# A change to a kernel

A Trainium2 kernel in Tile. Each change is traced through the code before it is run; then its result is given, and at the end why.

## The inputs

The reference program's inputs, by name, type and shape:

~~~text
x: float32 [32, 256, 256]
ctx_1024: float32 [32, 256, 256]
mask_1x1xSxS2_ik0: int32 [1, 1, 256, 256]
L0_attn_Wqa: float32 [256, 64]
L0_attn_Wqb: float32 [64, 256]
L0_attn_Wkva: float32 [256, 32]
L0_attn_Wkvb: float32 [32, 128]
L0_attn_Wout: float32 [256, 256]
L0_attn_bout: float32 [256]
L0_xattn_wq: float32 [256, 256]
L0_xattn_bq: float32 [256]
L0_xattn_wk: float32 [256, 256]
L0_xattn_bk: float32 [256]
L0_xattn_wv: float32 [256, 256]
L0_xattn_bv: float32 [256]
L0_xattn_wo: float32 [256, 256]
L0_xattn_bo: float32 [256]
L0_ffn_w1: float32 [1024, 256]
L0_ffn_b1: float32 [1024]
L0_ffn_w2: float32 [256, 1024]
L0_ffn_b2: float32 [256]
~~~

## The kernel

This version passes the check below.

~~~python
from contextlib import ExitStack
import numpy as np
import concourse.bass as bass
import concourse.tile as tile
from concourse import mybir
from concourse.masks import make_identity
from concourse._compat import with_exitstack
F32 = mybir.dt.float32
F32R = mybir.dt.float32r
BF16 = mybir.dt.bfloat16
F16 = mybir.dt.float16
F8 = mybir.dt.float8e4
I32 = mybir.dt.int32
AF = mybir.ActivationFunctionType
ALU = mybir.AluOpType
AX = mybir.AxisListType
PSUM = bass.MemoryType.PSUM
B, S, E = 32, 256, 256
H, KVH, D = 16, 4, 16
QL, KVL, FF = 64, 32, 1024
P = 128
G = 4
HB = 32
TOK = 2 * S
NI = B * S // TOK
NT = TOK // P
EC = E // P
FC = FF // P
SCALE = D ** -0.5
NEG_CAUSAL = -1.0e30
NEG_MASK = -float(2 ** 32)
LOWEST = -3.0e38
EPS = 1e-5
@with_exitstack
def decoder_layer(
    ctx: ExitStack,
    tc: tile.TileContext,
    x, ctxT, mask,
    w_a, w_q, w_k, w_v, w_out, b_out,
    x_wq, x_bq, x_wk, x_bk, x_wv, x_bv, x_wo, x_bo,
    f_w1, f_b1, f_w2, f_b2,
    cossin, ones2, low, sel,
    out,
):
    nc = tc.nc
    const = ctx.enter_context(tc.tile_pool(name="const", bufs=1))
    act = ctx.enter_context(tc.tile_pool(name="act", bufs=2))
    sm = ctx.enter_context(tc.tile_pool(name="sm", bufs=2))
    p_sc = ctx.enter_context(tc.tile_pool(name="p_sc", bufs=3, space=PSUM))
    p_mm = ctx.enter_context(tc.tile_pool(name="p_mm", bufs=2, space=PSUM))
    def mm_bank(name):
        return p_mm.tile([P, 512], F32, tag="mm", name=name)
    def two_banks(name):
        return p_sc.tile([P, 2, 512], F32, tag="sc", name=name)
    def fetch(t, src):
        nc.sync.dma_start(out=t, in_=src)
        return t
    def load(name, src):
        return fetch(const.tile(list(src.shape), src.dtype, name=name), src)
    def load_x(i):
        xt = act.tile([P, NT, E], F32, tag="x", name=f"x_{i}", bufs=5)
        return fetch(xt, x[i * TOK : (i + 1) * TOK, :].rearrange("(t p) e -> p t e", p=P))
    def load_ctx(i):
        ct = act.tile([P, EC, TOK], F32, tag="ctxT", name=f"ctxT_{i}", bufs=1)
        return fetch(ct, ctxT[:, i * TOK : (i + 1) * TOK].rearrange("(c p) t -> p c t", p=P))
    half = const.tile([P, NT], F32, name="half")
    nc.vector.memset(half, -0.5)
    ident = const.tile([P, P], F32, name="ident")
    make_identity(nc, ident)
    first = load_x(0)
    wa_sb = load("wa_sb", w_a)
    bout_sb = load("bout_sb", b_out)
    wk_f = fetch(sm.tile([P, 2, E], F32, tag="hl", name="wk_f"), w_k)
    wq_f = fetch(sm.tile([P, 2, E], F32, tag="hl", name="wq_f"), w_q)
    cs_sb = load("cs_sb", cossin)
    wv_f = fetch(sm.tile([P, KVH * D], F32, tag="ms", name="wv_f"), w_v)
    low_sb = load("low_sb", low)
    ones2_f = fetch(sm.tile([P, P], F32, tag="ms", name="ones2_f"), ones2)
    sel_f = fetch(act.tile([4 * H, 4, P], F32, tag="oT", name="sel_f"), sel)
    wk_s = const.tile([P, 2, E], F32R, name="wk_s")
    wq_s = [const.tile([P, 2, E], F32R, name=f"wq_{h}") for h in "hl"]
    wv_s = const.tile([P, KVH * D], F32R, name="wv_s")
    ones2_sb = const.tile([P, P], F32R, name="ones2_sb")
    sel_sb = const.tile([4 * H, 4, P], F32R, name="sel_sb")
    causal_qk = const.tile([P, 2, S], BF16, name="causal_qk")
    ident_h = const.tile([P, P], BF16, name="ident_h")
    mb_qk = const.tile([P, 2, S], BF16, name="mb_qk")
    mb_kq = const.tile([P, 2, S], BF16, name="mb_kq")
    keep = const.tile([P, S], F32, name="keep")
    w2_q = const.tile([P, FC, E], F8, name="w2_q")
    b2_q = const.tile([P, E], F16, name="b2_q")
    def latent_weights():
        nc.scalar.copy(wq_s[0], wq_f)
        nc.gpsimd.tensor_tensor(wq_s[1], wq_f, wq_s[0].bitcast(F32), ALU.subtract)
        for w, f in ((wk_s, wk_f), (wv_s, wv_f)):
            hi = sm.tile(list(f.shape), F32R, tag="t", name="hi_w")
            nc.scalar.copy(hi, f)
            nc.vector.scalar_tensor_tensor(w, hi.bitcast(F32), low_sb, f, ALU.mult, ALU.add)
    def score_constants():
        nc.vector.tensor_copy(ones2_sb, ones2_f)
        nc.gpsimd.tensor_copy(sel_sb, sel_f)
        tri_f = sm.tile([P, 2, S], F32, tag="t", name="tri_f")
        nc.gpsimd.memset(tri_f, 0.0)
        for c in range(2):
            nc.gpsimd.affine_select(
                out=tri_f[:, c, :], in_=tri_f[:, c, :], compare_op=ALU.is_ge, fill=NEG_CAUSAL,
                base=c * P, pattern=[[-1, S]], channel_multiplier=1,
            )
        nc.vector.tensor_copy(causal_qk, tri_f)
    def striped(name, shape, n, column):
        tiles = []
        for i in range(n):
            t = const.tile(shape, F32, name=f"{name}_{i}")
            nc.gpsimd.memset(t, 0.0)
            if column is not None:
                nc.gpsimd.memset(t[:, :, :, column : column + 1], 1.0)
            tiles.append(t)
        return tiles
    maxima = striped("maxima", [P, 2, 4, HB], 3, None)
    v_self = striped("v_self", [P, NT, KVH, HB], 1, 1)[0]
    v_cross = striped("v_cross", [P, NT, H, HB], 1, 1)[0]
    mask_t = act.tile([P, 2, 2, S], F32, tag="xn", name="mask_t")
    mask_sb = mask_t[:, 0].bitcast(I32)
    w2_f = [
        act.tile([P, FC // 2, E], F32, tag=tag, name=f"w2_f{h}", bufs=1)
        for h, tag in enumerate(("hq", "xnF"))
    ]
    b2_f = sm.tile([P, E], F32, tag="y16", name="b2_f")
    later = {}
    for name, src in (
        ("xwk", x_wk), ("xbk", x_bk), ("xwv", x_wv), ("xbv", x_bv), ("wout", w_out),
        ("xwq", x_wq), ("xbq", x_bq), ("xwo", x_wo), ("xbo", x_bo), ("w1", f_w1), ("b1", f_b1),
    ):
        later[name] = (const.tile(list(src.shape), src.dtype, name=f"{name}_sb"), src)
    xwk_sb, xbk_sb, xwv_sb, xbv_sb, wout_sb, xwq_sb, xbq_sb, xwo_sb, xbo_sb, w1_sb, b1_sb = (
        t for t, _ in later.values()
    )
    def fetch_later(*names):
        for n in names:
            fetch(*later[n])
    def fetch_mask():
        fetch(mask_sb, mask.rearrange("(c p) k -> p c k", p=P))
    def fetch_w2(h):
        fetch(w2_f[h], f_w2[:, h * FC // 2 : (h + 1) * FC // 2, :])
        if h == 1:
            fetch(b2_f, f_b2)
    def cross_mask():
        nc.vector.tensor_copy(ident_h, ident)
        masked = mask_t[:, 1]
        nc.vector.tensor_scalar(masked, mask_sb, 0.0, None, ALU.is_equal)
        allm = sm.tile([P, 2], F32, tag="ve", name="allm")
        nc.vector.tensor_reduce(allm, masked, AX.X, ALU.min)
        keep_c = sm.tile([P, 2], F32, tag="ve", name="keep_c")
        nc.vector.tensor_scalar(keep_c, allm, -1.0, 1.0, ALU.mult, ALU.add)
        keep_t = act.tile([P, 3, P], F32, tag="oT", name="keep_t")
        nc.vector.memset(keep_t[:, 2], 1.0)
        for c in range(2):
            nc.vector.tensor_scalar(
                masked[:, c, :], masked[:, c, :], keep_c[:, c : c + 1], NEG_MASK,
                ALU.mult, ALU.mult,
            )
            nc.vector.tensor_scalar(
                keep_t[:, c], keep_t[:, 2], keep_c[:, c : c + 1], None, ALU.mult
            )
        nc.vector.tensor_copy(mb_qk, masked)
        return masked, keep_t
    def cross_mask_rows(masked):
        ps = mm_bank("ps_mb")
        for kc in range(2):
            for qc in range(2):
                nc.tensor.transpose(
                    ps[:, kc * S + qc * P : kc * S + (qc + 1) * P],
                    masked[:, qc, kc * P : (kc + 1) * P], ident,
                )
        nc.vector.tensor_copy(mb_kq.rearrange("p c q -> p (c q)"), ps)
    def kept_rows(keep_t):
        ps = mm_bank("ps_keep")
        for c in range(2):
            nc.tensor.matmul(
                ps[:, c * P : (c + 1) * P], keep_t[:, c], ident, start=True, stop=True
            )
        nc.vector.tensor_copy(keep, ps[:, :S])
    def quantized(h):
        nc.vector.tensor_copy(
            w2_q[:, h * FC // 2 : (h + 1) * FC // 2, :], w2_f[h], saturate=False
        )
        if h == 1:
            nc.vector.tensor_copy(b2_q, b2_f)
    class Norm:
        def __init__(self, xin, name):
            self.x, self.name = xin, name
            self.stats = sm.tile([P, NT, 6], F32, tag="stats", name=f"stats_{name}")
            self.mv = sm.tile([P, NT, 2], F32, tag="mv", name=f"mv_{name}")
            self.ve = sm.tile([P, NT], F32, tag="ve", name=f"ve_{name}")
            self.rstd = sm.tile([P, NT], F32, tag="rstd", name=f"rstd_{name}")
            self.xn = act.tile([P, NT, E], F32, tag="xn", name=f"xn_{name}")
        def moments(self, t2):
            two = slice(2 * t2, 2 * t2 + 2)
            for t in range(2 * t2, 2 * t2 + 2):
                nc.vector.bn_stats(self.stats[:, t, :], self.x[:, t, :])
                nc.vector.bn_aggr(self.mv[:, t, :], self.stats[:, t, :])
            nc.gpsimd.tensor_scalar(self.ve[:, two], self.mv[:, two, 1], EPS, None, ALU.add)
            nc.gpsimd.tensor_tensor(self.rstd[:, two], self.ve[:, two], half[:, two], ALU.pow)
        def scaled(self, t2, row):
            two = slice(2 * t2, 2 * t2 + 2)
            for t in range(2 * t2, 2 * t2 + 2):
                nc.vector.tensor_scalar(
                    self.xn[:, t, :], self.x[:, t, :], self.mv[:, t, 0:1],
                    self.rstd[:, t : t + 1], ALU.subtract, ALU.mult,
                )
            if row is not None:
                nc.gpsimd.tensor_tensor(
                    self.x[:, two, :], self.x[:, two, :],
                    row.unsqueeze(1).to_broadcast([P, 2, E]), ALU.add,
                )
    def transposed(xn, xnT, c, name):
        ps = mm_bank(f"ps_T_{name}_{c}")
        for t in range(NT):
            nc.tensor.transpose(ps[:, t * P : (t + 1) * P], xn[:, t, c * P : (c + 1) * P], ident)
        nc.scalar.copy(xnT[:, c, :], ps)
    def spread(job, t, part, e):
        queue = nc.scalar if job.first and e == 1 else nc.sync
        queue.dma_start(out=t, in_=part[e * 64 : (e + 1) * 64])
    def queries(job, c, hl):
        for e in range(2):
            g = 2 * c + e
            t = act.tile([P, TOK], F32R, tag=f"q{g}{job.set}", name=f"q{g}_{job.name}", bufs=1)
            rows = t.bitcast(F32).rearrange("(r s) t -> s r t", s=2)
            for s in range(2):
                spread(job, rows[s], hl[:, s, :].bitcast(F32), e)
            job.q[g] = t
    def keys(job, c, hl):
        for e in range(2):
            g = 2 * c + e
            t = act.tile([P, 2, TOK], F32R, tag=f"k{g}{job.set}", name=f"k{g}_{job.name}", bufs=1)
            rows = t.bitcast(F32).rearrange("(r s) h t -> s r h t", s=2)
            for s in range(2):
                spread(job, rows[s], hl.bitcast(F32), e)
            job.k[g] = [t[:, h, :] for h in range(2)]
    def halves(name):
        return sm.tile([P, 2, TOK], F32R, tag="hl", name=f"hl_{name}")
    def split(name, r):
        hl = halves(name)
        nc.scalar.copy(hl[:, 0, :], r)
        nc.gpsimd.tensor_tensor(hl[:, 1, :], r, hl[:, 0, :].bitcast(F32), ALU.subtract)
        return hl
    def rope(name, parts, a, b, r):
        ps = mm_bank(f"ps_r_{name}")
        for m in range(2):
            for n, w in enumerate(parts):
                nc.tensor.matmul(
                    ps[:, m * S : (m + 1) * S], w[:, m, :], a[:, b * S : (b + 1) * S],
                    start=(n == 0), stop=(n == len(parts) - 1),
                )
        t = sm.tile([P, 2, S], F32, tag="t", name=f"t_{name}")
        nc.vector.tensor_tensor(t, ps.rearrange("p (m s) -> p m s", m=2), cs_sb, ALU.mult)
        nc.gpsimd.tensor_tensor(r[:, b * S : (b + 1) * S], t[:, 0, :], t[:, 1, :], ALU.add)
    def dense_pair(ps, t2, lhs, w, chunks):
        for t in range(2):
            for c in range(chunks):
                o = (2 * t2 + t) * P
                nc.tensor.matmul(
                    ps[:, t * E : (t + 1) * E], lhs[:, c, o : o + P], w[:, c, :],
                    start=(c == 0), stop=(c == chunks - 1),
                )
    class Job:
        def __init__(self, name, n, causal):
            self.name, self.set, self.causal, self.first = name, n % 2, causal, n == 0
            self.q, self.k = {}, {}
            self.num = {}
            self.mx, self.nmT, self.wT = {}, {}, {}
    units = [(g, b) for g in range(G) for b in range(2)]
    turn = [0]
    def row_max(job, u):
        g, b = units[u]
        mx = maxima[turn[0] % len(maxima)]
        turn[0] += 1
        pts = [two_banks(f"s1_{job.name}_{u}_{hp}") for hp in range(2)]
        for c in range(2):
            w = (c + 1) * P if job.causal else S
            for n, k_ in enumerate(job.k[g]):
                for j in range(4):
                    r = j * HB
                    nc.tensor.matmul(
                        pts[j // 2][:, j % 2, c * S : c * S + w],
                        job.q[g][r : r + HB, b * S + c * P : b * S + (c + 1) * P],
                        k_[r : r + HB, b * S : b * S + w],
                        start=(c == 0 and n == 0), stop=(c == 1 and n == 1),
                    )
        m = sm.tile([P, 2, 4], F32, tag="m", name=f"m_{job.name}_{u}")
        for j in range(4):
            for c in range(2):
                w = (c + 1) * P if job.causal else S
                ms = sm.tile([P, S], F32, tag="ms", name=f"ms_{job.name}_{u}_{j}_{c}")
                nc.vector.tensor_tensor_reduce(
                    ms[:, :w], pts[j // 2][:, j % 2, c * S : c * S + w],
                    (causal_qk if job.causal else mb_qk)[:, c, :w],
                    1.0, LOWEST, ALU.add, ALU.max, m[:, c, j : j + 1],
                )
        nc.vector.tensor_scalar(mx.bitcast(F32R)[:, :, :, 0], m, -1.0, None, ALU.mult)
        nc.vector.scalar_tensor_tensor(
            mx[:, :, :, 1], m, -1.0, mx[:, :, :, 0], ALU.mult, ALU.subtract
        )
        job.mx[u] = mx
    def max_rows(job, u):
        mx = job.mx.pop(u)
        ps = mm_bank(f"ps_max_{job.name}_{u}")
        for c in range(2):
            nc.tensor.transpose(
                ps[:, c * P : (c + 1) * P], mx[:, c].rearrange("p j r -> p (j r)"), ident
            )
        nmT = sm.tile([P, S], F32R, tag="nmT", name=f"nmT_{job.name}_{u}")
        nc.scalar.copy(nmT, ps[:, :S])
        job.nmT[u] = nmT
    def weigh(job, u):
        g, b = units[u]
        nmT = job.nmT.pop(u)
        pts = [two_banks(f"s2_{job.name}_{u}_{hp}") for hp in range(2)]
        for c in range(2):
            q0 = c * P if job.causal else 0
            kc = slice(b * S + c * P, b * S + (c + 1) * P)
            for n in range(3):
                for j in range(4):
                    r = j * HB
                    nc.tensor.matmul(
                        pts[j // 2][:, j % 2, c * S : c * S + S - q0],
                        job.k[g][n][r : r + HB, kc] if n < 2 else ones2_sb[r : r + HB, :],
                        job.q[g][r : r + HB, b * S + q0 : (b + 1) * S]
                        if n < 2 else nmT[r : r + HB, q0:S],
                        start=(c == 0 and n == 0), stop=(job.causal and c == 1 and n == 2),
                    )
        n = S + P if job.causal else 2 * S
        job.wT[u] = []
        for hp, pt in enumerate(pts):
            if not job.causal:
                for jj in range(2):
                    nc.tensor.matmul(
                        pt[:, jj, :], ident_h, mb_kq.rearrange("p c x -> p (c x)"),
                        start=False, stop=True,
                    )
            wT = sm.tile([P, 2, 2 * S], F32, tag=f"wT{hp}", name=f"wT_{job.name}_{u}_{hp}")
            nc.scalar.activation(wT[:, :, :n], pt[:, :, :n], AF.Exp, scale=SCALE)
            if job.causal:
                for jj in range(2):
                    o = wT[:, jj, :].rearrange("p (c x) -> p c x", c=4)[:, ::2, :]
                    nc.gpsimd.affine_select(
                        out=o, in_=o, compare_op=ALU.is_ge, fill=0.0, base=0,
                        pattern=[[0, 2], [1, P]], channel_multiplier=-1,
                    )
            job.wT[u].append(wT)
    def values(job, u):
        g, b = units[u]
        av = mm_bank(f"av_{job.name}_{u}")
        wTs = job.wT.pop(u)
        for c in range(2):
            q0 = c * P if job.causal else 0
            for j in range(4):
                head = g if job.causal else 4 * g + j
                nc.tensor.matmul(
                    av[j * HB : (j + 1) * HB, q0:S],
                    job.v[:, 2 * b + c, head, :],
                    wTs[j // 2][:, j % 2, c * S : c * S + S - q0],
                    start=(c == 0), stop=(c == 1),
                )
        if b == 0:
            job.num[g] = sm.tile([P, TOK], F32, tag="num", name=f"num_{job.name}_{g}", bufs=3)
        nc.scalar.copy(job.num[g][:, b * S : (b + 1) * S], av[:, :S])
        if b == 1:
            gather(job, g, job.num.pop(g))
    def gather(job, g, num):
        if g == 0:
            job.oT = act.tile([P, EC, TOK], F32, tag="oT", name=f"oT_{job.name}")
            job.den = sm.tile([2 * H, S], F32, tag="den", name=f"den_{job.name}")
        for b in range(2):
            nc.sync.dma_start(
                out=job.den[b * H + 4 * g : b * H + 4 * g + 4, :],
                in_=num[1::HB, b * S : (b + 1) * S],
            )
        nc.sync.dma_start(
            out=job.oT[g % 2 * 64 : g % 2 * 64 + 64, g // 2, :],
            in_=num.rearrange("(r s) t -> s r t", s=2)[0],
        )
    def invert(job):
        job.rec_f = sm.tile([2 * H, S], F32, tag="rec", name=f"rec_{job.name}", bufs=1)
        nc.vector.reciprocal(job.rec_f, job.den)
        job.rec = sm.tile([4 * H, S], F32R, tag="rechl", name=f"rechl_{job.name}", bufs=1)
        nc.scalar.copy(job.rec[: 2 * H], job.rec_f)
    def lower(job):
        hi = job.rec[: 2 * H].bitcast(F32)
        nc.vector.tensor_tensor(job.rec[2 * H :], job.rec_f, hi, ALU.subtract)
    def divide(job, c):
        ps = mm_bank(f"ps_d_{job.name}_{c}")
        for b in range(2):
            nc.tensor.matmul(
                ps[:, b * S : (b + 1) * S], sel_sb[:, 2 * c + b, :], job.rec,
                start=True, stop=True,
            )
        nc.vector.tensor_tensor(job.oT[:, c, :], ps, job.oT[:, c, :], ALU.mult)
    jobs, steps = [], []
    order = [("a", 0), ("a", 1)]
    for i in range(NI - 2):
        order += [("x", i), ("a", i + 2)]
    order += [("x", NI - 2), ("x", NI - 1)]
    where = {}
    for n, (kind, i) in enumerate(order):
        job = Job(f"{kind}{i}", n, kind == "a")
        where[kind, i] = (8 * n, job)
        steps += [(job, u) for u in range(8)]
    places = {}
    def at(pos, fn):
        places.setdefault(round(2 * pos), []).append(fn)
    def entries(i):
        s0, ja = where["a", i]
        c0, jx = where["x", i]
        st = {}
        tight = i in (0, NI - 1)
        def load():
            st["x"] = first if i == 0 else load_x(i)
        def ln(name, t2, pos, gap):
            def moments():
                if t2 == 0:
                    st["norm"] = Norm(st["x"], f"{name}{i}")
                st["norm"].moments(t2)
            def scaled():
                st["norm"].scaled(t2, {"a": bout_sb, "x": xbo_sb, "f": None}[name])
                if t2 == 1:
                    tag = "xnF" if name == "f" else "xnT"
                    st["xnT"] = act.tile([P, EC, TOK], F32, tag=tag, name=f"xnT_{name}{i}", bufs=1)
            at(pos, moments)
            at(pos + gap, scaled)
        def tr(name, c):
            return lambda: transposed(st["norm"].xn, st["xnT"], c, f"{name}{i}")
        def lat():
            ps = mm_bank(f"ps_lat_{i}")
            for c in range(EC):
                nc.tensor.matmul(
                    ps[: QL + KVL, :], wa_sb[:, c, :], st["xnT"][:, c, :],
                    start=(c == 0), stop=(c == EC - 1),
                )
            hl = halves(f"lat_{i}")
            n = QL + KVL
            nc.scalar.copy(hl[:n, 0, :], ps[:n])
            nc.vector.tensor_tensor(hl[:n, 1, :], ps[:n], hl[:n, 0, :].bitcast(F32), ALU.subtract)
            hl = hl.bitcast(F32)
            st["lq"] = sm.tile([P, TOK], F32R, tag="lq", name=f"lq_{i}", bufs=1)
            st["lk"] = sm.tile([P, TOK], F32R, tag="lk", name=f"lk_{i}", bufs=1)
            for s in range(4):
                nc.sync.dma_start(
                    out=st["lk"].bitcast(F32)[s * KVL : (s + 1) * KVL], in_=hl[QL:n, s % 2, :]
                )
            for s in range(2):
                nc.sync.dma_start(
                    out=st["lq"].bitcast(F32)[s * QL : (s + 1) * QL], in_=hl[:QL, s, :]
                )
        def rotated(kind, c, b):
            def run():
                if b == 0:
                    st["r"] = sm.tile([P, TOK], F32, tag="r", name=f"r{kind}_{i}_{c}")
                parts = [w[:, :, c * P : (c + 1) * P] for w in (wq_s if kind == "q" else [wk_s])]
                rope(f"{kind}{i}_{c}_{b}", parts, st["l" + kind], b, st["r"])
                if b == 1:
                    (keys if kind == "k" else queries)(ja, c, split(f"{kind}{i}_{c}", st["r"]))
            return run
        def value():
            ja.v = v_self
            ps = mm_bank(f"ps_v_{i}")
            for t in range(NT):
                nc.tensor.matmul(
                    ps[:, t * KVH * D : (t + 1) * KVH * D],
                    st["lk"][:, t * P : (t + 1) * P], wv_s, start=True, stop=True,
                )
            nc.scalar.copy(
                ja.v[:, :, :, 0::2],
                ps[:, : NT * KVH * D].rearrange("p (t h d) -> p t h d", t=NT, h=KVH),
            )
        def out_proj(job, w, t2):
            def run():
                ps = mm_bank(f"ps_o_{job.name}_{t2}")
                dense_pair(ps, t2, job.oT, w, EC)
                y = st["x"][:, 2 * t2 : 2 * t2 + 2, :].rearrange("p t e -> p (t e)")
                nc.vector.tensor_tensor(y, ps, y, ALU.add)
            return run
        def ctx_in():
            st["ctx"] = load_ctx(i)
        def xkey(c):
            def run():
                ps = mm_bank(f"ps_xk_{i}_{c}")
                for k in range(EC):
                    nc.tensor.matmul(
                        ps, xwk_sb[:, k, c * P : (c + 1) * P], st["ctx"][:, k, :],
                        start=(k == 0), stop=(k == EC - 1),
                    )
                hl = halves(f"xk{i}_{c}")
                b = xbk_sb[:, c : c + 1]
                nc.scalar.activation(hl[:, 0, :], ps, AF.Identity, bias=b)
                nc.vector.scalar_tensor_tensor(
                    hl[:, 1, :], ps, b, hl[:, 0, :].bitcast(F32), ALU.add, ALU.subtract
                )
                keys(jx, c, hl)
            return run
        def xvalue(t2):
            def run():
                jx.v = v_cross
                ps = mm_bank(f"ps_xv_{i}_{t2}")
                dense_pair(ps, t2, st["ctx"], xwv_sb, EC)
                for t in range(2):
                    nc.vector.tensor_tensor(
                        jx.v[:, 2 * t2 + t, :, 0::2],
                        ps[:, t * E : (t + 1) * E].rearrange("p (h d) -> p h d", h=H),
                        xbv_sb.rearrange("p (h d) -> p h d", h=H), ALU.add,
                    )
            return run
        def xquery(c):
            def run():
                ps = mm_bank(f"ps_xq_{i}_{c}")
                for k in range(EC):
                    nc.tensor.matmul(
                        ps, xwq_sb[:, k, c * P : (c + 1) * P], st["xnT"][:, k, :],
                        start=(k == 0), stop=(k == EC - 1),
                    )
                r = sm.tile([P, TOK], F32, tag="r", name=f"rx_{i}_{c}")
                nc.vector.scalar_tensor_tensor(
                    r.rearrange("p (b s) -> p b s", b=2),
                    ps.rearrange("p (b s) -> p b s", b=2), xbq_sb[:, c : c + 1],
                    keep.unsqueeze(1).to_broadcast([P, 2, S]), ALU.add, ALU.mult,
                )
                queries(jx, c, split(f"xq{i}_{c}", r))
            return run
        def hidden(f):
            def run():
                if f == 0:
                    st["hq"] = act.tile([P, FC, TOK], F8, tag="hq", name=f"hq_{i}", bufs=1)
                ps = mm_bank(f"ps_h_{i}_{f}")
                for c in range(EC):
                    nc.tensor.matmul(
                        ps, w1_sb[:, c, f * P : (f + 1) * P], st["xnT"][:, c, :],
                        start=(c == 0), stop=(c == EC - 1),
                    )
                nc.scalar.activation(
                    st["hq"][:, f, :], ps, AF.Relu, bias=b1_sb[:, f : f + 1], saturate=False
                )
            return run
        def final(t2):
            def run():
                ps = mm_bank(f"ps_y_{i}_{t2}")
                dense_pair(ps, t2, st["hq"], w2_q, FC)
                y16 = sm.tile([P, 2, E], F16, tag="y16", name=f"y16_{i}_{t2}")
                nc.vector.tensor_tensor(
                    y16, ps.rearrange("p (t e) -> p t e", t=2),
                    b2_q.unsqueeze(1).to_broadcast([P, 2, E]), ALU.add,
                )
                y = st["x"][:, 2 * t2 : 2 * t2 + 2, :]
                nc.gpsimd.tensor_tensor(y, y, y16, ALU.add)
                o = i * TOK + 2 * t2 * P
                nc.sync.dma_start(
                    out=out[o : o + 2 * P, :].rearrange("(t p) e -> p t e", p=P), in_=y
                )
            return run
        if i == 0:
            p = dict(load=-16, ln=-11, tr=-9, lat=-8, k0=-7, q0=-6, k1=0, q1=1, v=2)
        elif i == 1:
            p = dict(load=-9, ln=-8, tr=-5.5, lat=-5, k0=-4, q0=-3, k1=-2, q1=-1, v=2.5)
        else:
            p = dict(load=-16, ln=-11, tr=-9, lat=-8, k0=-7, q0=-6, k1=-5, q1=-4, v=-3)
        at(s0 + p["load"], load)
        for c in range(EC):
            ln("a", c, s0 + p["ln"] + c / 2, 1)
            at(s0 + p["tr"] + c / 2, tr("a", c))
            for b in range(2):
                for kind in "kq":
                    at(s0 + p[f"{kind}{c}"] + b / 2, rotated(kind, c, b))
        at(s0 + p["lat"], lat)
        at(s0 + p["v"], value)
        o = s0 + (12.5 if tight else 14)
        at(o - (1 if tight else 2), lambda: invert(ja))
        at(o - (0.5 if tight else 1.5), lambda: lower(ja))
        for t2 in range(2):
            at(o - 0.5 if tight else o - 1 + t2 / 2, lambda c=t2: divide(ja, c))
            at(o + t2 / 2, out_proj(ja, wout_sb, t2))
            ln("x", t2, o + t2 / 2, 0.5 if tight else 1)
        q = o + 2.5 if tight else c0 - 6.5
        for c in range(EC):
            at(o + 2 - tight / 2 + c / 2, tr("x", c))
            at(q + c / 2, xquery(c))
            at(c0 - 5.5 + c / 2, xkey(c))
            at(c0 + 2.5 if i == NI - 1 else c0 - 4.5 + c / 2, xvalue(c))
        at(c0 - 10, ctx_in)
        late = i >= NI - 2
        spots = (17.5, 18.5, 19.5, 20.5, 21.5, 23, 23.5, 25)
        if late:
            spots = [17 + f / 2 for f in range(FC)]
        at(c0 + 12, lambda: invert(jx))
        at(c0 + 12.5, lambda: lower(jx))
        for t2 in range(2):
            at(c0 + 13 + t2 / 2, lambda c=t2: divide(jx, c))
            at(c0 + 14 + t2 / 2, out_proj(jx, xwo_sb, t2))
            ln("f", t2, c0 + 14 + t2 / 2, 1)
            at(c0 + 16 + t2 / 2, tr("f", t2))
            at(c0 + (21 if late else 28.5) + t2 / 2, final(t2))
        for f, p in enumerate(spots):
            at(c0 + p, hidden(f))
    for i in range(NI):
        entries(i)
    at(-8, latent_weights)
    at(-5, score_constants)
    at(-1, fetch_mask)
    at(0.5, lambda: fetch_later("xwk", "xbk", "xwv", "xbv"))
    at(2.5, lambda: fetch_later("wout", "xwq", "xbq", "xwo", "xbo"))
    for h in range(2):
        at(4 + h, lambda h=h: fetch_w2(h))
    at(6, lambda: fetch_later("w1", "b1"))
    found = []
    at(4, lambda: found.extend(cross_mask()))
    at(5, lambda: cross_mask_rows(found[0]))
    at(5.5, lambda: kept_rows(found[1]))
    for h in range(2):
        at(7.5 + h, lambda h=h: quantized(h))
    ctx.enter_context(tc.manual_schedule(engines={mybir.EngineType.PE, mybir.EngineType.SP}))
    n = len(steps)
    for p in range(min(places), max(places) + 1):
        s, b = p // 2, p % 2
        got = lambda lag: steps[s - lag] if s >= 0 and 0 <= s - lag < n else None
        if b == 0:
            if got(0):
                row_max(*got(0))
            if got(1):
                max_rows(*got(1))
        else:
            if got(2):
                weigh(*got(2))
            if got(3):
                values(*got(3))
        for fn in places.get(p, []):
            fn()
def _column(b):
    return np.ascontiguousarray(b.reshape(-1, P).T)
def _chunks(w):
    return np.ascontiguousarray(w.reshape(-1, P, w.shape[1]).transpose(1, 0, 2))
def _swap(w):
    return w.reshape(w.shape[0], -1, 2)[:, :, ::-1].reshape(w.shape)
def _both(w):
    return np.ascontiguousarray(np.stack([w, _swap(w)], axis=1))
def _constants():
    inv = (np.float32(1.0) / np.float32(10000.0) ** (np.arange(0, D, 2, dtype=np.float32) / np.float32(D))).astype(np.float32)
    f = np.outer(np.arange(S, dtype=np.float32), inv).astype(np.float32)
    cs = np.zeros((P // D, D, 2, S), np.float32)
    c, s = np.cos(f).T, np.sin(f).T
    cs[:, 0::2, 0], cs[:, 1::2, 0] = c, c
    cs[:, 0::2, 1], cs[:, 1::2, 1] = -s, s
    sel = np.zeros((2, 2, 2, 8, 2, 2, 8, D), np.float32)
    for b in range(2):
        for c in range(2):
            for h in range(8):
                sel[:, b, c, h, c, b, h] = 1.0
    low = np.zeros((P, 1), np.float32)
    low[2 * KVL :] = -1.0
    ones2 = np.zeros((4, HB, P), np.float32)
    ones2[:, :2] = 1.0
    return {"cossin": cs.reshape(P, 2, S), "ones2": ones2.reshape(P, P), "low": low, "sel": sel.reshape(4 * H, 4, P)}
def _layout(a):
    wkvb = a["L0_attn_Wkvb"].reshape(KVL, KVH, D, 2)
    every = lambda b: np.ascontiguousarray(np.broadcast_to(b, (P, b.shape[0])))
    return {
        "x": a["x"].reshape(B * S, E),
        "ctxT": np.ascontiguousarray(a["ctx_1024"].reshape(B * S, E).T),
        "mask": a["mask_1x1xSxS2_ik0"].reshape(S, S),
        "w_a": _chunks(np.concatenate([a["L0_attn_Wqa"], a["L0_attn_Wkva"]], axis=1)),
        "w_q": np.tile(_both(a["L0_attn_Wqb"]), (2, 1, 1)),
        "w_k": np.tile(_both(np.repeat(wkvb[..., 0], H // KVH, axis=1).reshape(KVL, H * D)), (4, 1, 1)),
        "w_v": np.tile(wkvb[..., 1].reshape(KVL, KVH * D), (4, 1)),
        "w_out": _chunks(a["L0_attn_Wout"]),
        "b_out": every(a["L0_attn_bout"]),
        "x_wq": _chunks(a["L0_xattn_wq"].T),
        "x_bq": _column(a["L0_xattn_bq"]),
        "x_wk": _chunks(a["L0_xattn_wk"].T),
        "x_bk": _column(a["L0_xattn_bk"]),
        "x_wv": _chunks(a["L0_xattn_wv"].T),
        "x_bv": every(a["L0_xattn_bv"]),
        "x_wo": _chunks(a["L0_xattn_wo"].T),
        "x_bo": every(a["L0_xattn_bo"]),
        "f_w1": _chunks(a["L0_ffn_w1"].T),
        "f_b1": np.ascontiguousarray(a["L0_ffn_b1"].reshape(FC, P).T),
        "f_w2": _chunks(a["L0_ffn_w2"].T),
        "f_b2": every(a["L0_ffn_b2"]),
        **_constants(),
    }
def kernel(**inputs):
    import concourse.bacc as _bacc
    from concourse.bass_utils import run_bass_kernel_spmd as _run
    arrays = _layout({k: np.asarray(v) for k, v in inputs.items()})
    nc = _bacc.Bacc("TRN2", target_bir_lowering=False, num_devices=1)
    feeds, args = {}, []
    for name, v in arrays.items():
        v = np.ascontiguousarray(v)
        feeds[f"in_{name}"] = v
        args.append(
            nc.dram_tensor(f"in_{name}", v.shape, mybir.dt.from_np(v.dtype), kind="ExternalInput").ap()
        )
    args.append(nc.dram_tensor("out_y", (B * S, E), F32, kind="ExternalOutput").ap())
    with tile.TileContext(nc) as tc:
        decoder_layer(tc, *args)
    r = _run(nc, [feeds], core_ids=[0])
    return r.results[0]["out_y"].reshape(B, S, E)
~~~

## The check

Each version is built for the chip and then run in the instruction-level simulator with its race detector on. The run must end, and the outputs must be finite and agree with the reference within bounds. A version can fail by a data race, a semaphore race, a deadlock, NaN or inf, wrong values, a read of memory that it has not written, or a refusal by the build. The simulator fills memory that was never written with NaN and refuses most reads of bytes that still belong to an earlier tile. Tile gives a tile its slot at its first write; tiles of one tag take their slots in the order in which the code first writes them, while other ready work may be reordered; a deadlock over slots is found when the kernel is built.

## Change 1, to the kernel above

~~~diff
--- before.py
+++ after.py
@@ -560,6 +560,8 @@
             p = dict(load=-16, ln=-11, tr=-9, lat=-8, k0=-7, q0=-6, k1=0, q1=1, v=2)
         elif i == 1:
             p = dict(load=-9, ln=-8, tr=-5.5, lat=-5, k0=-4, q0=-3, k1=-2, q1=-1, v=2.5)
+        elif i == 2:
+            p = dict(load=-16, ln=-11, tr=-8, lat=-7, k0=-6, q0=-5, k1=-4, q1=-3, v=-2)
         else:
             p = dict(load=-16, ln=-11, tr=-9, lat=-8, k0=-7, q0=-6, k1=-5, q1=-4, v=-3)
         at(s0 + p["load"], load)
@@ -578,15 +580,15 @@
             at(o - 0.5 if tight else o - 1 + t2 / 2, lambda c=t2: divide(ja, c))
             at(o + t2 / 2, out_proj(ja, wout_sb, t2))
             ln("x", t2, o + t2 / 2, 0.5 if tight else 1)
-        q = o + 2.5 if tight else c0 - 6.5
+        q, gap = (o + 2.5, 0.5) if tight else (c0 - 7, 1)
         for c in range(EC):
             at(o + 2 - tight / 2 + c / 2, tr("x", c))
-            at(q + c / 2, xquery(c))
-            at(c0 - 5.5 + c / 2, xkey(c))
-            at(c0 + 2.5 if i == NI - 1 else c0 - 4.5 + c / 2, xvalue(c))
+            at(q + c * gap, xquery(c))
+            at(c0 - 5.5 + c, xkey(c))
+            at(c0 + 2.5 if i == NI - 1 else c0 - 5 + c, xvalue(c))
         at(c0 - 10, ctx_in)
         late = i >= NI - 2
-        spots = (17.5, 18.5, 19.5, 20.5, 21.5, 23, 23.5, 25)
+        spots = (17.5, 18.5, 19.5, 20.5, 21.5, 23, 23.5, 25.5)
         if late:
             spots = [17 + f / 2 for f in range(FC)]
         at(c0 + 12, lambda: invert(jx))
@@ -601,7 +603,7 @@
             at(c0 + p, hidden(f))
     for i in range(NI):
         entries(i)
-    at(-8, latent_weights)
+    at(-8.5, latent_weights)
     at(-5, score_constants)
     at(-1, fetch_mask)
     at(0.5, lambda: fetch_later("xwk", "xbk", "xwv", "xbv"))
@@ -615,7 +617,7 @@
     at(5.5, lambda: kept_rows(found[1]))
     for h in range(2):
         at(7.5 + h, lambda h=h: quantized(h))
-    ctx.enter_context(tc.manual_schedule(engines={mybir.EngineType.PE, mybir.EngineType.SP}))
+    ctx.enter_context(tc.manual_schedule(engines={mybir.EngineType.PE, mybir.EngineType.DVE, mybir.EngineType.Activation, mybir.EngineType.Pool, mybir.EngineType.SP}))
     n = len(steps)
     for p in range(min(places), max(places) + 1):
         s, b = p // 2, p % 2
~~~

### Trace

1. The hunks, in order.
 - Hunk 1 gives `i == 2` its own offsets: `tr`, `lat`, `k0`, `q0`, `k1`, `q1` and `v` move one step later. Among the tags it touches are `xnT`, `lq`, `lk`, `r`, `t`, `hl`, `k*1` and `q*1`, and it touches the buffer `v_self`.
 - Hunk 2 moves non-tight `xquery` to c0-7 and c0-6, `xkey` to c0-5.5 and c0-4.5, and `xvalue` to c0-5 and c0-4. Among what it touches are `xnT`, `r`, `hl`, `q*`, `k*`, `ctxT` and `v_cross`. The last early hidden spot moves from 25 to 25.5 (`hq`, `xnF`).
 - Hunk 3 moves `latent_weights` from -8 to -8.5 (`hl`, `t`, `ms`).
 - Hunk 4 adds DVE, Activation and Pool to the manual schedule. No shape or pool size changes.

2. Hunk 4 decides the method. With every engine in code order, a tile whose first write comes in the code before the last read of the tile holding its slot would block its engine. The question is whether any tag still does that. Each tag needs its interval from first write to last read, in step positions. Starts from `order`: a0 at 0, a1 at 8, x0 at 16, a2 at 24, x1 at 32, then a_i at 16i-8 and x_i at 16i+16 up to x14 at 240; x15 is at 248. Row maxima of unit u come at start+u, `max_rows` at +1, `weigh` at +2.5 and `values` at +3.5.

3. `xnT` has `bufs=1`; it is written by `transposed` and last read by `lat` or `xquery(1)`.
 - First trips: a0 -9 to -8; a1 2.5 to 3; x0 (o=12.5) 14 to 15.5; a2 now 16 to 17; x1 24 to 26.
 - The old a2 position, 15, came before x0's second `xquery` at 15.5. An in-order ACT copy would have waited on a read behind it. The new `tr=-8` removes that overlap.
 - Middle: a3 31 to 32, x2 40 to 42. Last: a15 223 to 224, x14 232 to 234, x15 246 to 247.5. All are disjoint.

4. `hl` has two slots, first taken by `wk_f` and `wq_f`. `lat` for i=0 at -8 writes the third tile. Entries are registered before `at(-8.5, latent_weights)`, so at equal positions `lat` would have come first. At -8.5 the reads by `latent_weights` precede it. Every other `hl` tile is written and handed to its DMAs within one function, so no later read holds a slot. `wq_s` and `wk_s` are written at -8.5 and first read by `rotated` at -6 and -7. Their source DMAs stand before the schedule block.

5. Moved q and k tiles, `bufs=1` per group and set, are last read by `weigh`.
 - x_i reuses a set from the job 16 steps earlier. Groups 0 and 1 are free after c0-10.5, groups 2 and 3 after c0-6.5. `xquery(1)` at c0-6 and `xkey(1)` at c0-4.5 come later.
 - For x1: q writes at 25 and 26; x0's last `weigh` at 25.5 covers groups 2 and 3.
 - a2: k and q emitted from 18.5 to 21.5; a1's last `weigh` is 17.5.
 - x15: queries at 247 and 247.5, a15's last `weigh` at 241.5.
 - First consumers: a2 starts at 24; x groups 2 and 3 start at c0+4. No read precedes its writer.

6. `v_cross` is one const buffer, so a reordered write would give wrong values rather than a stall. The previous x job's final `values` is at c0-5.5; the new `xvalue(0)` is at c0-5. For x14 that is 234.5 against 235. For x15 both `xvalue` calls are at 250.5, where x14's last `values` also lies, and the loop calls `values(*got(3))` before `places`. Its first reader is at 251.5. `v_self` for a2 is written at 22, after a1's last read at 18.5 and before 27.5. For a1 the write at 10.5 likewise follows a0's `values` at 10.5.

7. `ctxT`, one slot: load at c0-10, last read c0-4, next load c0+6. At the end x14 reads until 236, x15 loads at 238 and reads until 250.5. `lq` and `lk`: a0 -8 to 2, a1 3 to 10.5, a2 17 to 22, a3 from 32. These close.

8. `xn`, two slots: a0 -10 to -8.5, mask -1 to 5, a1 1 to 3, x0 13 to 14.5, a2 14 to 16.5, x1 23 to 24.5, a3 30 to 31.5, f0 31 to 32.5. There are never more than two live. The Norm statistics follow the same pattern; `allm` and `keep_c` at 4 fall after a1's `ve` reads at 0.5.

9. `oT`, two slots: `sel_f` is read at -5; `keep_t` 4 to 5.5; oT_a0 4.5 to 13; a1 12.5 to 22.5; x0 20.5 to 30.5; a2 28.5 to 38.5; near the end x13 until 238.5, x14 from 244.5, x15 from 252.5. The third tile always starts after the first one ends. `rec` and `rechl`, one slot: a0 11.5 to 12, a1 20 to 21.5, x0 28 to 29.5, a15 243.5 to 244, x14 from 252. At 12, `lower` is registered before `divide`.

10. `hq` and `xnF`: `w2_f` tiles are read at 7.5 and 8.5. hq_0 lives 33.5 to 45, hq_1 from 49.5. x13's `final` ends at 253, x14's `hidden` starts at 257 and its `final` ends at 261.5, x15's starts at 265. `xnF` is read until c0+25.5; the next `tr` is c0+32, or 256 against 249.5 at x14. The spot 25.5 stays before `final` at c0+28.5.

11. Rotating tiles: `wT` u+1 is written before `values(u)`, with u-1 already read one step earlier, so two slots suffice. `nmT` u+2 comes at u+3, after `weigh(u)` at u+2.5. `r`: a2's k and q pairs at 18, 19, 20 and 21 finish before the next allocation, so `st["r"]` is never overwritten between b=0 and b=1. The `x` loads are unchanged: x5 at 56 takes x0's slot, free after 45.

12. PSUM: every `mm` bank is written and evacuated inside one function; `sc` tiles likewise, in `row_max` or `weigh`. A blocked PE thus waits only on evacuations earlier in code. The first job's DMAs on `nc.scalar` wait on Pool's `hl` write, whose inputs are also earlier in code, so ACT forms no cycle. How the manual-schedule call works inside is not printed; its form with a set of engines is the one already used.

13. Weighing: arithmetic and operands are unchanged, and every slot's old readers precede its new first write in code. The riskiest new access is `xvalue(0)` at c0-5 over `v_cross`, closed by the prior `values` at c0-5.5. The riskiest slot is a2's `xnT`, closed by `tr=-8`. No fault was found; the forecast is a pass.

Verdict before the run: it passes the check (chance of passing: 90 in 100).

### Result

The version passed the check. It also gave the right result on a Trainium2 chip.

## Why change 1 passed

A near version deadlocked:

~~~text
DeadlockException: Deadlock detected!
Tile hl_lat_0_178 (needed by I-179, InstTensorCopy from kernel.py::442) is waiting for a slot of tag 'hl' of pool 'sm' (bufs=2); all of that tag's slots are held by wk_f_83, wq_f_85.
If the tiles on a line above must be live at the same time, raise bufs= for their tag or give some of them another tag.
  line 702, in kernel: with tile.TileContext(nc) as tc:
~~~

From that version to this one:

~~~diff
--- before.py
+++ after.py
@@ -581,13 +581,13 @@
             at(o + t2 / 2, out_proj(ja, wout_sb, t2))
             ln("x", t2, o + t2 / 2, 0.5 if tight else 1)
-        q = o + 2.5 if tight else c0 - 6.5
+        q, gap = (o + 2.5, 0.5) if tight else (c0 - 7, 1)
         for c in range(EC):
             at(o + 2 - tight / 2 + c / 2, tr("x", c))
-            at(q + c / 2, xquery(c))
-            at(c0 - 5.5 + c / 2, xkey(c))
-            at(c0 + 2.5 if i == NI - 1 else c0 - 4.5 + c / 2, xvalue(c))
+            at(q + c * gap, xquery(c))
+            at(c0 - 5.5 + c, xkey(c))
+            at(c0 + 2.5 if i == NI - 1 else c0 - 5 + c, xvalue(c))
         at(c0 - 10, ctx_in)
         late = i >= NI - 2
-        spots = (17.5, 18.5, 19.5, 20.5, 21.5, 23, 23.5, 25)
+        spots = (17.5, 18.5, 19.5, 20.5, 21.5, 23, 23.5, 25.5)
         if late:
             spots = [17 + f / 2 for f in range(FC)]
@@ -604,5 +604,5 @@
     for i in range(NI):
         entries(i)
-    at(-8, latent_weights)
+    at(-8.5, latent_weights)
     at(-5, score_constants)
     at(-1, fetch_mask)
~~~

The fragile place is tag `hl`, which has two slots. Both go first to `wk_f` and `wq_f`, written by DMAs that stand before the step loop. The next first write of that tag is `nc.scalar.copy(hl[:n, 0, :], ps[:n])` in `lat` for i=0, at s0-8 = -8. Their only readers are in `latent_weights`: `nc.scalar.copy(wq_s[0], wq_f)`, `nc.scalar.copy(hi, f)`, a Pool subtract and a DVE multiply-add.

`places` runs functions of one position in order of registration, and `entries(i)` registers before the `at(..., latent_weights)` line. With `at(-8, latent_weights)` the `lat` copy therefore precedes those reads in the code. `at(-8.5, latent_weights)` puts them half a step ahead, so both slots can be released before `lat` needs one.

The near version's message says this: `hl_lat_0_178` waits for tag `hl`, whose slots "are held by wk_f_83, wq_f_85". ACT, now in the manual set, likely stood at that copy with the freeing copies behind it in its own order. The message gives the waiting instruction and the holders, but not the blocked readers.

The kernel before the change, which also passed, had `at(-8, latent_weights)`. There only PE and SP were in the manual set, so ready ACT, Pool and DVE reads could go first. The deciding rule, a slot at first write and release after the readers, comes from the stated Tile rules and the message.

The trace in hindsight. Step 4 decided it: it named the two `hl` holders, the third tile in `lat`, the tie at -8 broken by registration order, and the -8.5 line that removes it. The near version's message confirms that point. Step 2's assumption that every engine in the set runs in code order rested on the unprinted inside of `tc.manual_schedule`. The near deadlock fits it and the pass does not contradict it. Step 13 put `v_cross` and `xnT` first among the risks; of the alternatives, the message shows only `hl` failing, and no version that fails on those two is shown. The result, on the chip as well, settles that no slot cycle remains in this version.

To carry over. When more engines are put into a manual order, check for each tag whose slots are held by preloaded tiles that the reads freeing them stand in the code before the next first write of that tag, including functions tied at one position.
